# A change to a kernel

A Trainium2 kernel in raw Bass. Each change is traced through the code before it is run; then its result is given, and at the end why.

## The inputs

The reference program's inputs, by name, type and shape:

~~~text
x: float32 [8, 112, 512]
ctx_1024: float32 [8, 375, 256]
L0_attn_wq: float32 [512, 512]
L0_attn_wk: float32 [512, 512]
L0_attn_wv: float32 [512, 512]
L0_attn_wo: float32 [512, 512]
L0_xattn_Wq: float32 [512, 2048]
L0_xattn_Wk: float32 [256, 2048]
L0_xattn_Wv: float32 [256, 2048]
L0_xattn_Wo: float32 [2048, 512]
L0_xattn_gq: float32 [128]
L0_xattn_gk: float32 [128]
L0_ffn_gate_w: float32 [8, 512]
L0_ffn_gate_bias: float32 [8]
L0_ffn_shared_gw: float32 [1408, 512]
L0_ffn_shared_dw: float32 [512, 704]
L0_ffn_up_w: float32 [8, 704, 512]
L0_ffn_down_w: float32 [8, 512, 352]
~~~

## The kernel

This version passes the check below. Parts that the changes do not touch are left out, as marked.

~~~python
from contextlib import ExitStack
import concourse.bass as bass
from concourse import mybir
F32 = mybir.dt.float32
F32R = mybir.dt.float32r
U32 = mybir.dt.uint32
ALU = mybir.AluOpType
ACT = mybir.ActivationFunctionType
AX_X = mybir.AxisListType.X
P = 128
BANK = 512
B, T, D = 8, 112, 512
TOK = B * T
DC = D // P
HALF = B // 2
# ... lines 16 to 21 left out
QUADS = SA_HEADS // QUAD
SA_SCALE = float(SA_DH) ** -0.5
XA_HEADS, XA_DH = 16, 128
KV, CD = 375, 256
CC = CD // P
KT_N = 3
KT = KV // KT_N
KVP = KV + 1
PAIRS = XA_HEADS // 2
PW = 2 * XA_DH
# ... lines 32 to 37 left out
TILES = TOK // P
UNIT_W = DC * 2 * HID + HC * D
# ... lines 40 to 42 left out
def hold(eng, sem, i, per, n):
    if isinstance(i, int) and i * per + n <= 0:
        return
    eng.wait_ge(sem, i * per + n)
# ... lines 47 to 54 left out
def round_high(pool, hi, raw, zero):
    zeros = zero[0:raw.shape[0], 0:1]
    if len(raw.shape) == 3:
        zeros = zeros.unsqueeze(2)
    return pool.tensor_tensor(hi, raw, zeros.broadcast_to(list(raw.shape)), ALU.add)
def three_products(pe, out, st_hi, st_lo, mv_hi, mv_lo, first, last):
    pe.matmul(out, st_hi, mv_hi, start=first, stop=False)
    pe.matmul(out, st_lo, mv_hi, start=False, stop=False)
    return pe.matmul(out, st_hi, mv_lo, start=False, stop=last)
def layer_norm_stages(env, sem, x, rows, tiles, groups=1):
# ... lines 65 to 85 left out
def turn_stages(nc, env, sem, norm_done, banks):
    resid, hi, lo, ident = env["resid"], env["xT_hi"], env["xT_lo"], env["ident"]
# ... lines 88 to 98 left out
    def low(dve, b):
        dve.wait_ge(sem["turn_hi"], b + 1)
        dve.tensor_tensor(lo[:, :, b * T:(b + 1) * T], views[b % 2], hi[:, :, b * T:(b + 1) * T].bitcast(F32),
                          ALU.subtract).then_inc(sem["turn_lo"], 1)
# ... lines 103 to 109 stand in the diff
    ctx_hi, ctx_lo = env["ctx_hi"], env["ctx_lo"]
    ln_stat = layer_norm_stages(env, env["self_norm"], resid, T, B)[0]
    with ExitStack() as es:
        def sb(name, shape, dt=F32):
            return es.enter_context(nc.sbuf_tensor("sa_" + name, shape, dt))
        def ps(name, shape):
            return es.enter_context(nc.psum_tensor("sa_" + name, shape, F32))
        xT_raw = sb("xT_raw", [P, DC, TOK])
        ctx_raw = sb("ctx_raw", [P, CC, B // 2 * KV])
        wv_raw = sb("wv_raw", [P, DC, D])
        wv_hi, wv_lo = sb("wv_hi", [P, DC, D], F32R), sb("wv_lo", [P, DC, D], F32R)
        w_raw = sb("w_raw", [P, 3, D])
        w_hi, w_lo = sb("w_hi", [P, 3, D], F32R), sb("w_lo", [P, 3, D], F32R)
        V = sb("V", [P, B, D])
# ... lines 124 to 127 left out
        probsT = sb("probsT", [P, 2, QUAD * T])
        o_nat = sb("o_nat", [P, 2, P])
        oT_hi, oT_lo = sb("oT_hi", [P, 2, T], F32R), sb("oT_lo", [P, 2, T], F32R)
# ... lines 131 to 134 left out
        o_ps = ps("o_ps", [P, BANK])
        y_ps = ps("y_ps", [P, BANK])
        proj_ps = ps("proj_ps", [P, BANK])
# ... lines 138 to 144 stand in the diff
        def split_qk_hi(pool, i, q):
            hold(pool, sem["qk_loaded"], i, 16, 16 * (q + 1))
            hold(pool, sem["proj_ready"], i, 4, 4 * q)
            round_high(pool, w_hi[:, 0:2, :], w_raw[:, 0:2, :], env["zero"]).then_inc(sem["qk_hi_done"], 1)
        def split_wo_hi(pool, i, q):
# ... lines 150 to 155 stand in the diff
                return None
            return 4 * (s // B) + p
        @block.sync
        def _(sp):
# ... lines 160 to 162 left out
            sp.dma_start(w_raw[:, 0:2, :], w_quads[0, :, 0:2, :]).then_inc(sem["qk_loaded"], 16)
            sp.dma_start(w_raw[:, 2, :], w_quads[0, :, 2, :]).then_inc(sem["wo_loaded"], 16)
            sp.dma_start(resid[0:T, :, :], x).then_inc(sem["x_loaded"], 16)
# ... lines 166 to 176 stand in the diff
            pool.memset(mask[:], 0.0).then_inc(sem["consts_set"], 1)
            pool.memset(env["neg_half"][:], -0.5).then_inc(sem["consts_set"], 1)
            pool.memset(env["ones"][:], 1.0).then_inc(sem["consts_set"], 1)
            pool.memset(env["zero"][:], 0.0).then_inc(sem["consts_set"], 1)
# ... lines 181 to 187 left out
            for half in range(2):
                cols = slice(half * (B // 2) * KV, (half + 1) * (B // 2) * KV)
                pool.wait_ge(sem["ctx_loaded"], 16 * (half + 1))
                round_high(pool, ctx_hi[:, :, cols], ctx_raw[:], env["zero"]).then_inc(sem["ctx_hi_done"], 1)
                pool.wait_ge(sem["ctx_hi_done"], half + 1)
                pool.tensor_tensor(ctx_lo[:, :, cols], ctx_raw[:], ctx_hi[:, :, cols].bitcast(F32),
                                   ALU.subtract).then_inc(sem["ctx_lo_done"], 1)
            def slot(s, i):
                if s % B == 5 and s // B + 1 < QUADS:
# ... lines 197 to 202 stand in the diff
            for c in range(DC):
                act.wait_ge(sem[f"wv_{c}_loaded"], 16)
                act.copy(wv_hi[:, c, :], wv_raw[:, c, :]).then_inc(sem["wv_hi_done"], 1)
# ... lines 206 to 208 left out
                act.wait_ge(sem["v_ready"], b + 1)
                act.copy(V[0:T, b, :], scores_ps[0:T, b % QUAD, :]).then_inc(sem["v_copied"], 1)
# ... lines 211 to 220 left out
                    hold(act, sem["oT_ready"], i, B, u + 1)
                    hold(act, sem["y_ready"], i, B, u - 1)
                    act.copy(oT_hi[:, u % 2, :], o_ps[:, 0:T]).then_inc(sem["oT_hi_done"], 1)
                u = s - 2
                if 0 <= u < N:
                    hold(act, sem["probsT_ready"], i, B, u + 1)
                    hold(act, sem["o_ready"], i, B, u - 1)
# ... lines 228 to 234 left out
                    hold(act, sem["probsT_ready"], i, B, u - 3)
# ... lines 236 to 245 left out
                                  ALU.subtract).then_inc(sem["wv_lo_done"], 1)
                dve.wait_ge(sem["xT_hi_done"], c + 1)
                dve.tensor_tensor(xT_lo[:, c, :], xT_raw[:, c, :], xT_hi[:, c, :].bitcast(F32),
                                  ALU.subtract).then_inc(sem["xT_lo_done"], 1)
# ... lines 250 to 264 left out
                    hold(dve, sem["oT_hi_done"], i, B, u + 1)
                    dve.tensor_tensor(oT_lo[:, u % 2, :], o_ps[:, 0:T], oT_hi[:, u % 2, :].bitcast(F32),
                                      ALU.subtract).then_inc(sem["oT_lo_done"], 1)
# ... lines 268 to 288 left out
                    hold(dve, sem["o_ready"], i, B, u + 1)
                    hold(dve, sem["inv_ready"], i, B, u + 1)
                    hold(dve, sem["oT_ready"], i, B, u - 1)
# ... lines 292 to 294 left out
                                      ALU.mult).then_inc(sem["o_scaled"], 1)
                u = s - 4
                if u >= 0:
                    hold(dve, sem["y_ready"], i, B, u + 1)
                    hold(dve, sem["y_added"], i, B, u)
                    dve.tensor_tensor(resid[0:T, u % B, :], resid[0:T, u % B, :], y_ps[0:T, :],
                                      ALU.add).then_inc(sem["y_added"], 1)
# ... lines 302 to 304 left out
                        dve.wait_ge(sem["y_added"], u + 1)
# ... lines 306 to 308 left out
        def _(pe):
            for start in range(0, B, QUAD):
                for c in range(DC):
                    pe.wait_ge(sem["wv_lo_done"], c + 1)
                    pe.wait_ge(sem["xT_lo_done"], c + 1)
                    for b in range(start, start + QUAD):
                        if start and c == 0:
                            pe.wait_ge(sem["v_copied"], b - QUAD + 1)
# ... lines 317 to 320 left out
                            mm.then_inc(sem["v_ready"], 1)
            def project(i, p):
                hold(pe, sem["qk_lo_done"], i, 1, p // 4 + 1)
                hold(pe, sem["proj_copied"], i, 4, p)
                g = p // 2 % 2
                for c in range(DC):
                    w = slice(c * P, (c + 1) * P)
                    mm = three_products(pe, proj_ps[:, 0:HT], w_hi[:, p % 2, w], w_lo[:, p % 2, w],
                                        xT_hi[:, c, g * HT:(g + 1) * HT], xT_lo[:, c, g * HT:(g + 1) * HT],
                                        c == 0, c == DC - 1)
                mm.then_inc(sem["proj_ready"], 1)
            project(0, 0)
            project(0, 1)
            pe.wait_ge(sem["v_copied"], B)
            pe.wait_ge(sem["consts_set"], 7)
            def slot(s, i):
                u = s - 4
                if u >= 0:
                    hold(pe, sem["o_scaled"], i, B, u + 1)
                    pe.transpose(o_ps[:, 0:T], o_nat[0:T, u % 2, :], ident[0:T, 0:T]).then_inc(sem["oT_ready"], 1)
# ... lines 341 to 355 left out
                    mm.then_inc(sem["probsT_ready"], 1)
# ... lines 357 to 362 left out
                    hold(pe, sem["oT_lo_done"], i, B, u)
# ... lines 364 to 367 left out
                    mm.then_inc(sem["o_ready"], 1)
                u = s - 4
                if u >= 0:
                    hold(pe, sem["wo_lo_done"], i, 1, u // B + 1)
                    hold(pe, sem["oT_lo_done"], i, B, u + 1)
                    hold(pe, sem["y_added"], i, B, u)
                    three_products(pe, y_ps[0:T, :], oT_hi[:, u % 2, :], oT_lo[:, u % 2, :], w_hi[:, 2, :], w_lo[:, 2, :],
# ... lines 375 to 382 stand in the diff
    ln_power, ln_apply = layer_norm_stages(env, env["self_norm"], resid, T, B)[1:]
    next_stat = layer_norm_stages(env, env["cross_norm"], resid, T, B)[0]
    with ExitStack() as es:
        def sb(name, shape, dt=F32):
            return es.enter_context(nc.sbuf_tensor("xa_" + name, shape, dt))
        def ps(name, shape):
            return es.enter_context(nc.psum_tensor("xa_" + name, shape, F32))
        wq_raw, wk_raw, wv_raw, wo_raw = (sb("wq_raw", [P, DC, PW]), sb("wk_raw", [P, CC, PW]),
                                          sb("wv_raw", [P, CC, PW]), sb("wo_raw", [P, 2, D]))
        wq_hi, wq_lo = sb("wq_hi", [P, DC, PW], F32R), sb("wq_lo", [P, DC, PW], F32R)
        wk_hi, wk_lo = sb("wk_hi", [P, CC, PW], F32R), sb("wk_lo", [P, CC, PW], F32R)
        wv_hi, wv_lo = sb("wv_hi", [P, CC, PW], F32R), sb("wv_lo", [P, CC, PW], F32R)
        wo_hi, wo_lo = sb("wo_hi", [P, 2, D], F32R), sb("wo_lo", [P, 2, D], F32R)
# ... lines 396 to 398 left out
        q_ms, q_scale = sb("q_ms", [P, 2, 2, HALF]), sb("q_scale", [P, 2, 2, HALF])
        k_sq, k_hat = sb("k_sq", [P, KT_N * PW]), sb("k_hat", [P, KT_N * PW])
# ... lines 401 to 424 stand in the diff
        def split_hi(pool, i, q, name, raw, hi, done, per, count):
            hold(pool, sem[name + "_loaded"], i, 16, 16 * (q + 1))
            hold(pool, sem[done], i, per, count)
            round_high(pool, hi[:], raw[:], env["zero"]).then_inc(sem[name + "_hi_done"], 1)
        def split_lo(dve, i, q, name, raw, hi, lo):
# ... lines 430 to 444 stand in the diff
                     (wq_raw, "wq", slice(0, 4 * PW)), (wo_raw, "wo", slice(8 * PW, 12 * PW)))
            for raw, name, cols in loads:
# ... lines 447 to 458 stand in the diff
            pool.memset(kT_lo[:, :, KV:KVP].bitcast(F32), 0.0).then_inc(sem["pads_set"], 1)
# ... lines 460 to 466 stand in the diff
                               ALU.mult).then_inc(sem["gain_ready"], 1)
            def query_scale(i, k):
                g = k % 2
                hold(pool, sem["qms_done"], i, 2, k + 1)
                hold(pool, sem["exp_done"], i, 2 * B, B * (k - 1))
# ... lines 472 to 479 stand in the diff
                    pool.tensor_tensor(k_ms[0:KT, :], k_ss[0:KT, :], sum_eps[0:KT, :], ALU.add).then_inc(sem["kms_done"], 1)
                    hold(pool, sem["kms_done"], i, B, u + 1)
# ... lines 482 to 490 stand in the diff
                u = s - 1
                if 0 <= u < N:
                    hold(pool, sem["inv_done"], i, B, u + 1)
# ... lines 494 to 501 stand in the diff
                if s == 0:
# ... lines 503 to 505 left out
        def _(act):
            def queries_out(i, p):
                g, h = p // 2 % 2, p % 2
                hold(act, sem["q_ready"], i, 4, p + 1)
                act.activation(qT_hi[:, h, g * HT:(g + 1) * HT], y_ps[:, 0:HT], ACT.Copy,
                               scale=gain[:, 0:1]).then_inc(sem["q_hi_done"], 1)
                if h == 0:
# ... lines 513 to 539 stand in the diff
                    hold(act, sem["probsT_ready"], i, B, u - 1)
                    for h in range(2):
                        act.activation(probs[0:T, u % 2, h, :], scores_ps[0:T, h, 0:KV], ACT.Exp,
# ... lines 543 to 557 stand in the diff
                if s == 0:
# ... lines 559 to 563 left out
            run_slots(act, slot, HEAD, LAG, PAIRS)
        @block.vector
# ... lines 566 to 572 stand in the diff
                hold(dve, sem["q_sq_done"], i, 4, p + 1)
                dve.scalar_tensor_tensor(out=qT_lo[:, h, cols], in0=y_ps[:, 0:HT], scalar=gain[:, 0:1],
                                         in1=qT_hi[:, h, cols].bitcast(F32), op0=ALU.mult,
                                         op1=ALU.subtract).then_inc(sem["q_lo_done"], 1)
            def mean_squares(i, k):
                hold(dve, sem["qss_ready"], i, 2, k + 1)
                hold(dve, sem["q_scale_done"], i, 2, k - 1)
# ... lines 580 to 599 stand in the diff
                    dve.tensor_tensor(resid[0:T, u % B, :], resid[0:T, u % B, :], y_ps[0:T, :],
                                      ALU.add).then_inc(sem["y_added"], 1)
                    if u >= N - B:
                        dve.wait_ge(sem["y_added"], u + 1)
# ... lines 604 to 619 stand in the diff
                    hold(dve, sem["bias_ready"], i, B, u)
                    dve.tensor_reduce(row_max[0:T, u % 2, :], scores_ps[0:T, :, 0:KV], AX_X, ALU.max).then_inc(sem["max_done"], 1)
# ... lines 622 to 624 left out
                    dve.scalar_tensor_tensor(out=bias[0:T, u % 2, :], in0=row_max[0:T, u % 2, :], scalar=-1.0,
                                             in1=q_scale[0:T, u % B // HALF, :, u % HALF], op0=ALU.mult,
# ... lines 627 to 651 stand in the diff
                k = squares_after(s)
                if k is not None:
# ... lines 654 to 664 left out
        def _(pe):
            def project(out, u, tile, w_hi, w_lo):
                cols = slice(u % B * KV + tile * KT, u % B * KV + (tile + 1) * KT)
                for c in range(CC):
                    mm = three_products(pe, out, ctx_hi[:, c, cols], ctx_lo[:, c, cols], w_hi[:, c, :], w_lo[:, c, :],
                                        c == 0, c == CC - 1)
                return mm
            def queries(i, p):
                g, h = p // 2 % 2, p % 2
                hold(pe, sem["wq_lo_done"], i, 1, p // 4 + 1)
                hold(pe, sem["q_lo_done"], i, 4, p)
                for c in range(DC):
                    w = slice(h * XA_DH, (h + 1) * XA_DH)
                    mm = three_products(pe, y_ps[:, 0:HT], wq_hi[:, c, w], wq_lo[:, c, w],
                                        xT_hi[:, c, g * HT:(g + 1) * HT], xT_lo[:, c, g * HT:(g + 1) * HT],
                                        c == 0, c == DC - 1)
                mm.then_inc(sem["q_ready"], 1)
            def sum_squares(i, k):
                hold(pe, sem["q_sq_done"], i, 4, 2 * k + 2)
                hold(pe, sem["q_lo_done"], i, 4, 2 * k + 2)
                for h in range(2):
                    for b in range(HALF):
                        at = h * HALF + b
# ... lines 688 to 693 stand in the diff
                    hold(pe, sem["wk_lo_done"], i, 1, u // B + 1)
# ... lines 695 to 725 stand in the diff
                    hold(pe, sem["q_lo_done"], i, 4, 4 * (u // B) + 2 * (u % B // HALF) + 2)
                    hold(pe, sem["exp_done"], i, 2 * B, 2 * u)
                    cols = slice(u % B * T, (u % B + 1) * T)
# ... lines 729 to 733 left out
                if 0 <= u < N:
                    hold(pe, sem["probs_done"], i, B, u + 1)
# ... lines 736 to 767 stand in the diff
                        turn(pe, b)
                    pe.wait_ge(sem["turn_lo"], B)
                    queries(0, 0)
# ... lines 771 to 777 stand in the diff
                if k is not None:
# ... lines 779 to 781 left out
def experts(nc, env, gateT, gate_bias, w_units, sorted_x, sorted_y, out):
# ... lines 783 to 786 left out
    RING = 3
    with ExitStack() as es:
        def sb(name, shape, dt=F32):
            return es.enter_context(nc.sbuf_tensor("ex_" + name, shape, dt))
        def ps(name, shape):
            return es.enter_context(nc.psum_tensor("ex_" + name, shape, F32))
        rows = sb("rows", [P, TILES, D])
        raw = sb("raw", [P, RING, UNIT_W])
# ... lines 795 to 806 left out
        before, every = sb("before", [P, P]), sb("every", [P, P])
# ... lines 808 to 819 left out
        y_ps = ps("y_ps", [P, 2, BANK])
        turn_ps = ps("turn_ps", [P, 2, BANK])
# ... lines 822 to 828 left out
        sem = {n: es.enter_context(nc.semaphore("ex_" + n)) for n in names + LN_SEMS + TURN_SEMS}
# ... lines 830 to 853 left out
                    sp.wait_ge(sem["y_ready"], downs_before(u - RING + 1))
# ... lines 855 to 902 left out
            round_high(pool, gate_hi[:], gate_w[:], env["zero"]).then_inc(sem["gate_hi_done"], 1)
# ... lines 904 to 932 left out
                    pool.wait_ge(sem["y_ready"], TILES)
                round_high(pool, h_hi[0:m, c, cols], h_full[0:m, k % 2, :], env["zero"]).then_inc(sem["h_hi_done"], 1)
# ... lines 935 to 981 left out
                    act.wait_ge(sem["y_ready"], TILES)
# ... lines 983 to 1094 left out
                dve.wait_ge(sem["y_ready"], n + 1)
# ... lines 1096 to 1103 left out
                dve.wait_ge(sem["y_ready"], n + 1)
# ... lines 1105 to 1158 left out
        def _(pe):
# ... lines 1160 to 1213 left out
                mm.then_inc(sem["y_ready"], 1)
# ... lines 1215 to 1248 left out
                mm.then_inc(sem["y_ready"], 1)
# ... lines 1250 to 1274 left out
            for k in range(1, UPS):
# ... lines 1276 to 1284 stand in the diff
        env = {
            "resid": sb("resid", [P, B, D]),
            "xT_hi": sb("xT_hi", [P, DC, TOK], F32R),
            "xT_lo": sb("xT_lo", [P, DC, TOK], F32R),
            "ident": sb("ident", [P, P]),
            "neg_half": sb("neg_half", [P, 8]),
            "ones": sb("ones", [P, 2]),
            "zero": sb("zero", [P, 1]),
            "ln_stats": sb("ln_stats", [P, B, 6]),
            "ln_mv": sb("ln_mv", [P, B, 2]),
            "ln_rstd": sb("ln_rstd", [P, B]),
        }
        for norm in ("self_norm", "cross_norm"):
            env[norm] = {n: es.enter_context(nc.semaphore(f"{norm}_{n}")) for n in LN_SEMS}
# ... lines 1299 to 1306 stand in the diff
    import concourse.bacc as bacc
# ... lines 1308 to 1312 left out
    ctx = a["ctx_1024"]
# ... lines 1314 to 1320 left out
        cols = slice(q * PW, (q + 1) * PW)
# ... lines 1322 to 1334 left out
    arrays = {
# ... lines 1336 to 1341 stand in the diff
        "gains": np.stack([a["L0_xattn_gq"], a["L0_xattn_gk"]], axis=1),
        "gateT": chunks(a["L0_ffn_gate_w"].T),
# ... lines 1344 to 1353 left out
~~~

## The check

Each version is built for the chip and then run in the instruction-level simulator with its race detector on. The run must end, and the outputs must be finite and agree with the reference within bounds. A version can fail by a data race, a semaphore race, a deadlock, NaN or inf, wrong values, a read of memory that it has not written, or a refusal by the build. The simulator fills memory that was never written with NaN and refuses most reads of bytes that still belong to an earlier tile.

## Change 1, to the kernel above

~~~diff
--- before.py
+++ after.py
@@ -103,7 +103,7 @@
     return turn, high, low
 LN_SEMS = ["ln_stat", "ln_mean", "ln_eps", "ln_pow", "ln_done"]
 TURN_SEMS = ["turned", "turn_hi", "turn_lo"]
-def self_attention(nc, env, xT, x, ctxT, wvT, w_quads):
+def self_attention(nc, env, xT, x, ctxT, ctx_nat, wvT, w_quads, ctx_split):
     LAG, HEAD = 4, 5
     N = QUADS * B
     resid, xT_hi, xT_lo, ident = env["resid"], env["xT_hi"], env["xT_lo"], env["ident"]
@@ -138,7 +138,8 @@
         names = """x_loaded qk_loaded wo_loaded ctx_loaded xT_hi_done xT_lo_done wv_hi_done wv_lo_done
             consts_set ctx_hi_done ctx_lo_done v_ready v_copied proj_ready proj_copied qk_hi_done qk_lo_done wo_hi_done
             wo_lo_done scores_ready masked_done max_ready negmax_ready exp_done probsT_ready probsT_copied o_ready inv_ready
-            o_scaled oT_ready oT_hi_done oT_lo_done y_ready y_added""".split()
+            o_scaled oT_ready oT_hi_done oT_lo_done y_ready y_added
+            nat_loaded nat_hi_done nat_lo_done nat_stored""".split()
         names += [f"{array}_{c}_loaded" for array in ("wv", "xT") for c in range(DC)]
         sem = {n: es.enter_context(nc.semaphore("sa_" + n)) for n in names}
         block = es.enter_context(nc.Block())
@@ -150,6 +151,17 @@
             hold(pool, sem["wo_loaded"], i, 16, 16 * (q + 1))
             hold(pool, sem["y_ready"], i, B, B * q)
             round_high(pool, w_hi[:, 2, :], w_raw[:, 2, :], env["zero"]).then_inc(sem["wo_hi_done"], 1)
+        flat, spare = xT_raw[:].rearrange("p c t -> p (c t)"), wv_raw[:].rearrange("p c n -> p (c n)")
+        NAT = 2 * KT_N * CD
+        def nat(view, lo):
+            return view[0:KT, lo:lo + NAT].rearrange("p (b n) -> p b n", b=2)
+        nat_raw, nat_hi, nat_lo = nat(flat, 0), nat(flat, NAT).bitcast(F32R), nat(spare, 0).bitcast(F32R)
+        def split_nat(pool, i, r):
+            hold(pool, sem["nat_loaded"], i, 16, 16 * (r + 1))
+            hold(pool, sem["nat_stored"], i, 32, 32 * r)
+            round_high(pool, nat_hi, nat_raw, env["zero"]).then_inc(sem["nat_hi_done"], 1)
+            hold(pool, sem["nat_hi_done"], i, 1, r + 1)
+            pool.tensor_tensor(nat_lo, nat_raw, nat_hi.bitcast(F32), ALU.subtract).then_inc(sem["nat_lo_done"], 1)
         def proj_in(s):
             p = {1: 2, 2: 3, 6: 4, 7: 5}.get(s % B)
             if p is None or 4 * (s // B) + p >= 4 * QUADS:
@@ -166,11 +178,24 @@
             sp.dma_start(ctx_raw[:], ctxT[:, :, 0:B // 2 * KV]).then_inc(sem["ctx_loaded"], 16)
             sp.wait_ge(sem["ctx_lo_done"], 1)
             sp.dma_start(ctx_raw[:], ctxT[:, :, B // 2 * KV:B * KV]).then_inc(sem["ctx_loaded"], 16)
+            def load_nat(r):
+                sp.dma_start(nat_raw, ctx_nat[r]).then_inc(sem["nat_loaded"], 16)
+            def store_nat(r):
+                sp.dma_start(ctx_split[r, :, 0], nat_hi.bitcast(F32)).then_inc(sem["nat_stored"], 16)
+                sp.dma_start(ctx_split[r, :, 1], nat_lo.bitcast(F32)).then_inc(sem["nat_stored"], 16)
+            sp.wait_ge(sem["xT_lo_done"], DC)
+            load_nat(0)
             with sp.Fori(1, QUADS) as q:
                 sp.wait_ge(sem["qk_lo_done"], q)
                 sp.dma_start(w_raw[:, 0:2, :], w_quads[q, :, 0:2, :]).then_inc(sem["qk_loaded"], 16)
+                sp.wait_ge(sem["nat_lo_done"], q)
+                store_nat(q - 1)
+                load_nat(q)
                 sp.wait_ge(sem["wo_lo_done"], q)
                 sp.dma_start(w_raw[:, 2, :], w_quads[q, :, 2, :]).then_inc(sem["wo_loaded"], 16)
+            sp.wait_ge(sem["nat_lo_done"], QUADS)
+            store_nat(QUADS - 1)
+            sp.wait_ge(sem["nat_stored"], 32 * QUADS)
         @block.gpsimd
         def _(pool):
             pool.memset(ident[:], 0.0).then_inc(sem["consts_set"], 1)
@@ -197,6 +222,10 @@
                     split_qk_hi(pool, i, s // B + 1)
                 if s % B == 4 and s // B >= 1:
                     split_wo_hi(pool, i, s // B)
+                if s % B == 7 and s // B < QUADS:
+                    if s < B:
+                        pool.wait_ge(sem["wv_lo_done"], DC)
+                    split_nat(pool, i, s // B)
             run_slots(pool, slot, HEAD, LAG, QUADS)
         @block.scalar
         def _(act):
@@ -375,8 +404,8 @@
                                    True, True).then_inc(sem["y_ready"], 1)
             run_slots(pe, slot, HEAD, LAG, QUADS)
     return sorted(handle.num for handle in sem.values())
-def cross_attention(nc, env, w_pairs, gains, ended):
-    LAG, HEAD = 3, 3
+def cross_attention(nc, env, w_pairs, gains, ctx_split, ended):
+    LAG, HEAD = 5, 5
     N = PAIRS * B
     resid, xT_hi, xT_lo, ident = env["resid"], env["xT_hi"], env["xT_lo"], env["ident"]
     ctx_hi, ctx_lo = env["ctx_hi"], env["ctx_lo"]
@@ -401,24 +430,26 @@
         k_ss, k_ms, k_inv = sb("k_ss", [P, 2 * KT_N]), sb("k_ms", [P, 2 * KT_N]), sb("k_inv", [P, 2 * KT_N])
         sum_eps = sb("sum_eps", [P, 2 * KT_N])
         kT_hi, kT_lo = sb("kT_hi", [P, 2, KVP], F32R), sb("kT_lo", [P, 2, KVP], F32R)
-        V = sb("V", [P, 4, KT_N * PW])
+        nat = sb("nat", [P, 2, 2, KT_N * CD], F32R)
         probs = sb("probs", [P, 2, 2, KV])
-        probsT = sb("probsT", [P, 2, 2, KT_N * T])
-        oT_hi, oT_lo = sb("oT_hi", [P, 2, 2, T], F32R), sb("oT_lo", [P, 2, 2, T], F32R)
+        probsT_hi, probsT_lo = sb("probsT_hi", [P, 2, KT_N * T], F32R), sb("probsT_lo", [P, 2, KT_N * T], F32R)
+        cT_hi, cT_lo = sb("cT_hi", [P, CC, 2, 2 * T], F32R), sb("cT_lo", [P, CC, 2, 2 * T], F32R)
+        oT_hi, oT_lo = sb("oT_hi", [P, 2, 2 * T], F32R), sb("oT_lo", [P, 2, 2 * T], F32R)
         row_max, bias = sb("row_max", [P, 2, 2]), sb("bias", [P, 2, 2])
         row_sum, inv_sum = sb("row_sum", [P, 2, 2]), sb("inv_sum", [P, 2, 2])
         k01_ps = ps("k01_ps", [P, BANK])
-        kv2_ps = ps("kv2_ps", [P, BANK])
-        v01_ps = ps("v01_ps", [P, BANK])
+        k2_ps = ps("k2_ps", [P, BANK])
+        c_ps = ps("c_ps", [P, BANK])
         turn_ps = ps("turn_ps", [P, 2, BANK])
         scores_ps = ps("scores_ps", [P, 2, BANK])
         y_ps = ps("y_ps", [P, BANK])
         names = """wq_loaded wk_loaded wv_loaded wo_loaded gains_loaded gain_ready pads_set
             wq_hi_done wq_lo_done wk_hi_done wk_lo_done wv_hi_done wv_lo_done wo_hi_done wo_lo_done
             q_ready q_hi_done q_sq_done q_lo_done qss_ready qms_done q_scale_done
-            k_ready k_sq_done kss_done kms_done kinv_done khat_done v_ready v_copied
+            k_ready k_sq_done kss_done kms_done kinv_done khat_done
             kT_ready kT_hi_done kT_lo_done scores_ready max_done bias_ready exp_done inv_done probs_done
-            probsT_ready probsT_0_done probsT_1_done o_ready oT_hi_done oT_lo_done y_ready y_added""".split()
+            probsT_ready probsT_hi_done probsT_lo_done c_ready cT_hi_done cT_lo_done o_ready oT_hi_done oT_lo_done
+            y_ready y_added nat_0_loaded nat_1_loaded""".split()
         sem = {n: es.enter_context(nc.semaphore("xa_" + n)) for n in names + TURN_SEMS}
         turn, turn_high, turn_low = turn_stages(nc, env, sem, env["self_norm"]["ln_done"], [scores_ps[:, 0], scores_ps[:, 1]])
         block = es.enter_context(nc.Block())
@@ -430,15 +461,21 @@
             hold(dve, sem[name + "_hi_done"], i, 1, q + 1)
             dve.tensor_tensor(lo[:], raw[:], hi[:].bitcast(F32), ALU.subtract).then_inc(sem[name + "_lo_done"], 1)
         def proj_after(s):
-            p = {1: 2, 2: 3, 5: 4, 6: 5}.get(s % B)
+            p = {1: 2, 3: 3, 5: 4, 7: 5}.get(s % B)
             if p is None or 4 * (s // B) + p >= 4 * PAIRS:
                 return None
             return 4 * (s // B) + p
         def squares_after(s):
-            k = {3: 1, 7: 2}.get(s % B)
-            if k is None or 2 * (s // B) + k >= 2 * PAIRS:
+            k = {0: 0, 4: 1}.get(s % B)
+            if s == 0 or k is None or 2 * (s // B) + k >= 2 * PAIRS:
                 return None
             return 2 * (s // B) + k
+        def joined_in(s):
+            if s % 2 or s < 4 or s - 3 >= N:
+                return None
+            return (s - 4) // 2
+        c_view = c_ps[:, 0:CC * 2 * T].rearrange("p (c h t) -> p c h t", c=CC, h=2)
+        o_view = y_ps[:, 0:4 * T].rearrange("p (h t) -> p h t", h=2)
         @block.sync
         def _(sp):
             loads = ((wk_raw, "wk", slice(4 * PW, 6 * PW)), (wv_raw, "wv", slice(6 * PW, 8 * PW)),
@@ -447,12 +484,28 @@
                 sp.dma_start(raw[:].rearrange("p a n -> p (a n)"), w_pairs[0, :, cols]).then_inc(sem[name + "_loaded"], 16)
                 if name == "wq":
                     sp.dma_start(gain_in[:], gains).then_inc(sem["gains_loaded"], 16)
+            def load_nat(b, i, u):
+                if u >= 2:
+                    hold(sp, sem["c_ready"], i, B, u - 1)
+                sp.dma_start(nat[0:KT, b % 2].bitcast(F32), ctx_split[b // 2, :, :, b % 2, :]).then_inc(sem[f"nat_{b % 2}_loaded"], 16)
+            def load_weights(q, name):
+                raw, cols = {name: (raw, cols) for raw, name, cols in loads}[name]
+                sp.wait_ge(sem[name + "_lo_done"], q)
+                sp.dma_start(raw[:].rearrange("p a n -> p (a n)"), w_pairs[q, :, cols]).then_inc(sem[name + "_loaded"], 16)
+            load_nat(0, 0, 0)
+            load_nat(1, 0, 1)
             sp.sem_clear(range(ended[0], ended[-1] + 1))
-            with sp.Fori(1, PAIRS) as q:
-                for raw, name, cols in loads[2:3] + loads[0:2] + loads[3:4]:
-                    sp.wait_ge(sem[name + "_lo_done"], q)
-                    sp.dma_start(raw[:].rearrange("p a n -> p (a n)"),
-                                 w_pairs[q, :, cols]).then_inc(sem[name + "_loaded"], 16)
+            with sp.Fori(0, PAIRS - 1) as i:
+                load_weights(i + 1, "wq")
+                load_weights(i + 1, "wk")
+                load_nat(2, i, 2)
+                load_weights(i + 1, "wv")
+                load_nat(3, i, 3)
+                load_weights(i + 1, "wo")
+                for u in range(4, B + 2):
+                    load_nat(u % B, i, u)
+            for u in range(N - B + 2, N):
+                load_nat(u % B, 0, u)
         @block.gpsimd
         def _(pool):
             pool.memset(kT_hi[:, :, KV:KVP].bitcast(F32), 0.0).then_inc(sem["pads_set"], 1)
@@ -460,7 +513,6 @@
             pool.memset(sum_eps[:], XA_DH * RMS_EPS).then_inc(sem["pads_set"], 1)
             ln_power(pool)
             split_hi(pool, 0, 0, "wk", wk_raw, wk_hi, "k_ready", B, 0)
-            split_hi(pool, 0, 0, "wv", wv_raw, wv_hi, "v_ready", 2 * B, 0)
             split_hi(pool, 0, 0, "wq", wq_raw, wq_hi, "q_ready", 4, 0)
             pool.wait_ge(sem["gains_loaded"], 16)
             pool.tensor_scalar(gain[:], gain_in[:, 0:1], gain_in[:, 1:2], XA_SCALE * XA_DH, ALU.mult,
@@ -472,8 +524,14 @@
                 pool.tensor_tensor(q_scale[0:T, g], q_ms[0:T, g], env["neg_half"][0:T, 0:2 * HALF].rearrange(
                     "p (a b) -> p a b", a=2), ALU.pow).then_inc(sem["q_scale_done"], 1)
             def slot(s, i):
-                if s % B == 0 and 1 <= s // B < PAIRS:
-                    split_hi(pool, i, s // B, "wv", wv_raw, wv_hi, "v_ready", 2 * B, 2 * B * (s // B))
+                if s % B == 5 and s // B + 1 < PAIRS:
+                    q = s // B + 1
+                    split_hi(pool, i, q, "wq", wq_raw, wq_hi, "q_ready", 4, 4 * q)
+                    split_lo(pool, i, q, "wq", wq_raw, wq_hi, wq_lo)
+                if s % B == 3 and s // B < PAIRS:
+                    split_hi(pool, i, s // B, "wv", wv_raw, wv_hi, "o_ready", HALF, HALF * (s // B))
+                if s % B == 4 and s // B < PAIRS:
+                    split_hi(pool, i, s // B, "wo", wo_raw, wo_hi, "y_ready", B, B * (s // B))
                 u = s
                 if u < N:
                     hold(pool, sem["kss_done"], i, B, u + 1)
@@ -482,9 +540,6 @@
                     hold(pool, sem["khat_done"], i, 2 * B, 2 * u)
                     pool.tensor_tensor(k_inv[0:KT, :], k_ms[0:KT, :], env["neg_half"][0:KT, 0:2 * KT_N],
                                        ALU.pow).then_inc(sem["kinv_done"], 1)
-                if s % B == 3 and s // B + 1 < PAIRS:
-                    q = s // B + 1
-                    split_hi(pool, i, q, "wq", wq_raw, wq_hi, "q_ready", 4, 4 * q)
                 if s % B == 7 and s // B + 1 < PAIRS:
                     q = s // B + 1
                     split_hi(pool, i, q, "wk", wk_raw, wk_hi, "k_ready", 2 * B, 2 * B * q)
@@ -494,8 +549,6 @@
                     pool.tensor_tensor(probs[0:T, u % 2], probs[0:T, u % 2],
                                        inv_sum[0:T, u % 2, :].unsqueeze(2).broadcast_to([T, 2, KV]),
                                        ALU.mult).then_inc(sem["probs_done"], 1)
-                if s % B == 2 and s // B < PAIRS:
-                    split_hi(pool, i, s // B, "wo", wo_raw, wo_hi, "y_ready", B, B * (s // B))
                 k = squares_after(s)
                 if k is not None:
                     query_scale(i, k)
@@ -513,27 +566,30 @@
                     hold(act, sem["qss_ready"], i, 2, p // 2)
                 act.activation(q_sq[:, h, :], y_ps[:, 0:HT], ACT.Square).then_inc(sem["q_sq_done"], 1)
             def slot(s, i):
+                u = s - 3
+                if 0 <= u < N:
+                    hold(act, sem["c_ready"], i, B, u + 1)
+                    if u % 2 == 0:
+                        hold(act, sem["o_ready"], i, HALF, u // 2)
+                    act.copy(cT_hi[:, :, :, u % 2 * T:(u % 2 + 1) * T], c_view).then_inc(sem["cT_hi_done"], 1)
                 u = s
                 if u < N:
                     hold(act, sem["k_ready"], i, 2 * B, 2 * u + 1)
                     hold(act, sem["kss_done"], i, B, u)
                     act.activation(k_sq[0:KT, 0:2 * PW], k01_ps[0:KT, :], ACT.Square).then_inc(sem["k_sq_done"], 1)
-                    hold(act, sem["k_ready"], i, 2 * B, 2 * u + 2)
-                    act.activation(k_sq[0:KT, 2 * PW:3 * PW], kv2_ps[0:KT, 0:PW], ACT.Square).then_inc(sem["k_sq_done"], 1)
                 u = s - 1
                 if 0 <= u < N:
                     hold(act, sem["kT_ready"], i, B, u + 1)
                     act.copy(kT_hi[:, :, 0:KV], turn_ps[:, :, 0:KV]).then_inc(sem["kT_hi_done"], 1)
                 u = s
                 if u < N:
-                    hold(act, sem["v_ready"], i, 2 * B, 2 * u + 1)
-                    hold(act, sem["o_ready"], i, B, u - 3)
-                    act.copy(V[0:KT, u % 4, 0:2 * PW], v01_ps[0:KT, :]).then_inc(sem["v_copied"], 1)
+                    hold(act, sem["k_ready"], i, 2 * B, 2 * u + 2)
+                    act.activation(k_sq[0:KT, 2 * PW:3 * PW], k2_ps[0:KT, 0:PW], ACT.Square).then_inc(sem["k_sq_done"], 1)
                 u = s - 2
                 if 0 <= u < N:
                     hold(act, sem["probsT_ready"], i, B, u + 1)
-                    hold(act, sem["o_ready"], i, B, u - 1)
-                    act.copy(probsT[0:KT, u % 2, 0, :], turn_ps[0:KT, 0, 0:KT_N * T]).then_inc(sem["probsT_0_done"], 1)
+                    hold(act, sem["c_ready"], i, B, u)
+                    act.copy(probsT_hi[0:KT], turn_ps[0:KT, :, 0:KT_N * T]).then_inc(sem["probsT_hi_done"], 1)
                 u = s - 1
                 if 0 <= u < N:
                     hold(act, sem["bias_ready"], i, B, u + 1)
@@ -543,15 +599,11 @@
                                        bias=bias[0:T, u % 2, h:h + 1],
                                        scale=q_scale[0:T, u % B // HALF, h, u % HALF:u % HALF + 1],
                                        accum_out=row_sum[0:T, u % 2, h:h + 1]).then_inc(sem["exp_done"], 1)
-                u = s
-                if u < N:
-                    hold(act, sem["v_ready"], i, 2 * B, 2 * u + 2)
-                    act.copy(V[0:KT, u % 4, 2 * PW:3 * PW], kv2_ps[0:KT, PW:2 * PW]).then_inc(sem["v_copied"], 1)
-                u = s - 2
-                if 0 <= u < N:
-                    hold(act, sem["o_ready"], i, B, u + 1)
-                    hold(act, sem["y_ready"], i, B, u - 1)
-                    act.copy(oT_hi[:, u % 2], turn_ps[:, :, 0:T]).then_inc(sem["oT_hi_done"], 1)
+                j = joined_in(s)
+                if j is not None:
+                    hold(act, sem["o_ready"], i, HALF, j + 1)
+                    hold(act, sem["y_ready"], i, B, 2 * j)
+                    act.copy(oT_hi[:], o_view).then_inc(sem["oT_hi_done"], 1)
                 p = proj_after(s)
                 if p is not None:
                     queries_out(i, p)
@@ -566,7 +618,6 @@
         def _(dve):
             ln_apply(dve)
             split_lo(dve, 0, 0, "wk", wk_raw, wk_hi, wk_lo)
-            split_lo(dve, 0, 0, "wv", wv_raw, wv_hi, wv_lo)
             def queries_out(i, p):
                 g, h = p // 2 % 2, p % 2
                 cols = slice(g * HT, (g + 1) * HT)
@@ -580,20 +631,18 @@
                 dve.tensor_scalar(q_ms[0:T, k % 2].rearrange("p a b -> p (a b)"), y_ps[0:T, 0:2 * HALF], XA_DH * RMS_EPS,
                                   None, ALU.add).then_inc(sem["qms_done"], 1)
             def slot(s, i):
-                if s % B == 0 and 1 <= s // B < PAIRS:
-                    split_lo(dve, i, s // B, "wv", wv_raw, wv_hi, wv_lo)
-                u = s
-                if u < N:
-                    hold(dve, sem["k_sq_done"], i, 2 * B, 2 * u + 2)
-                    hold(dve, sem["kms_done"], i, B, u)
-                    dve.tensor_reduce(k_ss[0:KT, :], k_sq[0:KT, :].rearrange("p (a d) -> p a d", d=XA_DH), AX_X,
-                                      ALU.add).then_inc(sem["kss_done"], 1)
+                u = s - 3
+                if 0 <= u < N:
+                    hold(dve, sem["cT_hi_done"], i, B, u + 1)
+                    part = slice(u % 2 * T, (u % 2 + 1) * T)
+                    dve.tensor_tensor(cT_lo[:, :, :, part], c_view, cT_hi[:, :, :, part].bitcast(F32),
+                                      ALU.subtract).then_inc(sem["cT_lo_done"], 1)
                 u = s - 1
                 if 0 <= u < N:
                     hold(dve, sem["kT_hi_done"], i, B, u + 1)
                     dve.tensor_tensor(kT_lo[:, :, 0:KV], turn_ps[:, :, 0:KV], kT_hi[:, :, 0:KV].bitcast(F32),
                                       ALU.subtract).then_inc(sem["kT_lo_done"], 1)
-                u = s - 3
+                u = s - 5
                 if 0 <= u < N:
                     hold(dve, sem["y_ready"], i, B, u + 1)
                     hold(dve, sem["y_added"], i, B, u)
@@ -604,16 +653,10 @@
                         next_stat(dve, u % B)
                 u = s
                 if u < N:
-                    hold(dve, sem["kinv_done"], i, B, u + 1)
-                    hold(dve, sem["kT_ready"], i, B, u)
-                    dve.tensor_tensor(k_hat[0:KT, 0:2 * PW].rearrange("p (a d) -> p a d", d=XA_DH),
-                                      k01_ps[0:KT, :].rearrange("p (a d) -> p a d", d=XA_DH),
-                                      k_inv[0:KT, 0:4].unsqueeze(2).broadcast_to([KT, 4, XA_DH]),
-                                      ALU.mult).then_inc(sem["khat_done"], 1)
-                    dve.tensor_tensor(k_hat[0:KT, 2 * PW:3 * PW].rearrange("p (a d) -> p a d", d=XA_DH),
-                                      kv2_ps[0:KT, 0:PW].rearrange("p (a d) -> p a d", d=XA_DH),
-                                      k_inv[0:KT, 4:6].unsqueeze(2).broadcast_to([KT, 2, XA_DH]),
-                                      ALU.mult).then_inc(sem["khat_done"], 1)
+                    hold(dve, sem["k_sq_done"], i, 2 * B, 2 * u + 2)
+                    hold(dve, sem["kms_done"], i, B, u)
+                    dve.tensor_reduce(k_ss[0:KT, :], k_sq[0:KT, :].rearrange("p (a d) -> p a d", d=XA_DH), AX_X,
+                                      ALU.add).then_inc(sem["kss_done"], 1)
                 u = s - 1
                 if 0 <= u < N:
                     hold(dve, sem["scores_ready"], i, B, u + 1)
@@ -627,25 +670,36 @@
                                              op1=ALU.mult).then_inc(sem["bias_ready"], 1)
                 u = s - 2
                 if 0 <= u < N:
-                    hold(dve, sem["probsT_ready"], i, B, u + 1)
-                    hold(dve, sem["o_ready"], i, B, u - 1)
-                    dve.tensor_copy(probsT[0:KT, u % 2, 1, :], turn_ps[0:KT, 1, 0:KT_N * T]).then_inc(sem["probsT_1_done"], 1)
-                if s % B == 3 and s // B + 1 < PAIRS:
-                    split_lo(dve, i, s // B + 1, "wq", wq_raw, wq_hi, wq_lo)
-                if s % B == 7 and s // B + 1 < PAIRS:
-                    split_lo(dve, i, s // B + 1, "wk", wk_raw, wk_hi, wk_lo)
+                    hold(dve, sem["probsT_hi_done"], i, B, u + 1)
+                    dve.tensor_tensor(probsT_lo[0:KT], turn_ps[0:KT, :, 0:KT_N * T], probsT_hi[0:KT].bitcast(F32),
+                                      ALU.subtract).then_inc(sem["probsT_lo_done"], 1)
+                u = s
+                if u < N:
+                    hold(dve, sem["kinv_done"], i, B, u + 1)
+                    hold(dve, sem["kT_ready"], i, B, u)
+                    dve.tensor_tensor(k_hat[0:KT, 0:2 * PW].rearrange("p (a d) -> p a d", d=XA_DH),
+                                      k01_ps[0:KT, :].rearrange("p (a d) -> p a d", d=XA_DH),
+                                      k_inv[0:KT, 0:4].unsqueeze(2).broadcast_to([KT, 4, XA_DH]),
+                                      ALU.mult).then_inc(sem["khat_done"], 1)
+                    dve.tensor_tensor(k_hat[0:KT, 2 * PW:3 * PW].rearrange("p (a d) -> p a d", d=XA_DH),
+                                      k2_ps[0:KT, 0:PW].rearrange("p (a d) -> p a d", d=XA_DH),
+                                      k_inv[0:KT, 4:6].unsqueeze(2).broadcast_to([KT, 2, XA_DH]),
+                                      ALU.mult).then_inc(sem["khat_done"], 1)
                 u = s - 1
                 if 0 <= u < N:
                     hold(dve, sem["exp_done"], i, 2 * B, 2 * (u + 1))
                     hold(dve, sem["probs_done"], i, B, u - 1)
                     dve.reciprocal(inv_sum[0:T, u % 2, :], row_sum[0:T, u % 2, :]).then_inc(sem["inv_done"], 1)
-                u = s - 2
-                if 0 <= u < N:
-                    hold(dve, sem["oT_hi_done"], i, B, u + 1)
-                    dve.tensor_tensor(oT_lo[:, u % 2], turn_ps[:, :, 0:T], oT_hi[:, u % 2].bitcast(F32),
-                                      ALU.subtract).then_inc(sem["oT_lo_done"], 1)
-                if s % B == 2 and s // B < PAIRS:
+                if s % B == 3 and s // B < PAIRS:
+                    split_lo(dve, i, s // B, "wv", wv_raw, wv_hi, wv_lo)
+                if s % B == 4 and s // B < PAIRS:
                     split_lo(dve, i, s // B, "wo", wo_raw, wo_hi, wo_lo)
+                if s % B == 7 and s // B + 1 < PAIRS:
+                    split_lo(dve, i, s // B + 1, "wk", wk_raw, wk_hi, wk_lo)
+                j = joined_in(s)
+                if j is not None:
+                    hold(dve, sem["oT_hi_done"], i, HALF, j + 1)
+                    dve.tensor_tensor(oT_lo[:], o_view, oT_hi[:].bitcast(F32), ALU.subtract).then_inc(sem["oT_lo_done"], 1)
                 p = proj_after(s)
                 if p is not None:
                     queries_out(i, p)
@@ -688,6 +742,27 @@
                         mm = pe.matmul(y_ps[0:T, at:at + 1], q_sq[:, h, b * T:(b + 1) * T], env["ones"][:, 0:1],
                                        start=True, stop=True)
                 mm.then_inc(sem["qss_ready"], 1)
+            def context_of(u, i):
+                hold(pe, sem["probsT_lo_done"], i, B, u + 1)
+                hold(pe, sem[f"nat_{u % 2}_loaded"], i, 16 * HALF, 16 * (u // 2 + 1))
+                hold(pe, sem["cT_lo_done"], i, B, u)
+                for c in range(CC):
+                    for t in range(KT_N):
+                        at = slice(t * CD + c * P, t * CD + (c + 1) * P)
+                        cols = slice(t * T, (t + 1) * T)
+                        mm = three_products(pe, c_view[:, c], nat[0:KT, u % 2, 0, at], nat[0:KT, u % 2, 1, at],
+                                            probsT_hi[0:KT, :, cols], probsT_lo[0:KT, :, cols], t == 0, t == KT_N - 1)
+                mm.then_inc(sem["c_ready"], 1)
+            def join(s, i, j):
+                hold(pe, sem["wv_lo_done"], i, 1, j // HALF + 1)
+                hold(pe, sem["cT_lo_done"], i, B, 2 * j + 2)
+                hold(pe, sem["y_added"], i, B, s - 4)
+                for h in range(2):
+                    w = slice(h * XA_DH, (h + 1) * XA_DH)
+                    for c in range(CC):
+                        mm = three_products(pe, o_view[:, h], wv_hi[:, c, w], wv_lo[:, c, w], cT_hi[:, c, h], cT_lo[:, c, h],
+                                            c == 0, c == CC - 1)
+                mm.then_inc(sem["o_ready"], 1)
             def slot(s, i):
                 u = s
                 if u < N:
@@ -695,31 +770,28 @@
                     hold(pe, sem["khat_done"], i, 2 * B, 2 * u)
                     project(k01_ps[0:KT, 0:PW], u, 0, wk_hi, wk_lo)
                     project(k01_ps[0:KT, PW:2 * PW], u, 1, wk_hi, wk_lo).then_inc(sem["k_ready"], 1)
-                    hold(pe, sem["v_copied"], i, 2 * B, 2 * u)
-                    project(kv2_ps[0:KT, 0:PW], u, 2, wk_hi, wk_lo).then_inc(sem["k_ready"], 1)
                 u = s - 1
                 if 0 <= u < N:
                     hold(pe, sem["khat_done"], i, 2 * B, 2 * u + 2)
-                    hold(pe, sem["oT_lo_done"], i, B, u - 1)
+                    hold(pe, sem["probsT_lo_done"], i, B, u - 1)
                     for h in range(2):
                         for t in range(KT_N):
                             at = (2 * t + h) * XA_DH
                             mm = pe.transpose(turn_ps[:, h, t * KT:(t + 1) * KT], k_hat[0:KT, at:at + XA_DH], ident[0:KT, 0:KT])
                     mm.then_inc(sem["kT_ready"], 1)
-                u = s - 3
+                u = s - 5
                 if 0 <= u < N:
                     hold(pe, sem["wo_lo_done"], i, 1, u // B + 1)
-                    hold(pe, sem["oT_lo_done"], i, B, u + 1)
+                    hold(pe, sem["oT_lo_done"], i, HALF, u // 2 + 1)
                     read_out(s, i)
+                    part = slice(u % 2 * T, (u % 2 + 1) * T)
                     for h in range(2):
-                        mm = three_products(pe, y_ps[0:T, :], oT_hi[:, u % 2, h, :], oT_lo[:, u % 2, h, :], wo_hi[:, h, :],
+                        mm = three_products(pe, y_ps[0:T, :], oT_hi[:, h, part], oT_lo[:, h, part], wo_hi[:, h, :],
                                             wo_lo[:, h, :], h == 0, h == 1)
                     mm.then_inc(sem["y_ready"], 1)
                 u = s
                 if u < N:
-                    hold(pe, sem["wv_lo_done"], i, 1, u // B + 1)
-                    project(v01_ps[0:KT, 0:PW], u, 0, wv_hi, wv_lo)
-                    project(v01_ps[0:KT, PW:2 * PW], u, 1, wv_hi, wv_lo).then_inc(sem["v_ready"], 1)
+                    project(k2_ps[0:KT, 0:PW], u, 2, wk_hi, wk_lo).then_inc(sem["k_ready"], 1)
                 u = s - 1
                 if 0 <= u < N:
                     hold(pe, sem["kT_lo_done"], i, B, u + 1)
@@ -736,32 +808,25 @@
                     if s - 1 < N:
                         hold(pe, sem["kT_lo_done"], i, B, u + 2)
                     else:
-                        hold(pe, sem["oT_lo_done"], i, B, u)
+                        hold(pe, sem["probsT_lo_done"], i, B, u)
                     for h in range(2):
                         for t in range(KT_N):
                             mm = pe.transpose(turn_ps[0:KT, h, t * T:(t + 1) * T], probs[0:T, u % 2, h, t * KT:(t + 1) * KT],
                                               ident[0:T, 0:T])
                     mm.then_inc(sem["probsT_ready"], 1)
-                u = s
-                if u < N:
-                    hold(pe, sem["khat_done"], i, 2 * B, 2 * u + 2)
-                    project(kv2_ps[0:KT, PW:2 * PW], u, 2, wv_hi, wv_lo).then_inc(sem["v_ready"], 1)
+                p, k, j = proj_after(s), squares_after(s), joined_in(s)
+                if p is not None:
+                    hold(pe, sem["y_added"], i, B, s - 4)
+                    queries(i, p)
+                if j is not None:
+                    join(s, i, j)
                 u = s - 2
                 if 0 <= u < N:
-                    hold(pe, sem["v_copied"], i, 2 * B, 2 * u + 2)
-                    for h in range(2):
-                        hold(pe, sem[f"probsT_{h}_done"], i, B, u + 1)
-                        for t in range(KT_N):
-                            at = (2 * t + h) * XA_DH
-                            mm = pe.matmul(turn_ps[:, h, 0:T], V[0:KT, u % 4, at:at + XA_DH],
-                                           probsT[0:KT, u % 2, h, t * T:(t + 1) * T], start=(t == 0), stop=(t == KT_N - 1))
-                    mm.then_inc(sem["o_ready"], 1)
-                p, k = proj_after(s), squares_after(s)
-                if p is not None:
-                    hold(pe, sem["y_added"], i, B, s - 2)
-                    queries(i, p)
+                    context_of(u, i)
                 if k is not None:
-                    hold(pe, sem["y_added"], i, B, s - 2)
+                    hold(pe, sem["y_added"], i, B, s - 4)
+                    if j is not None:
+                        hold(pe, sem["oT_lo_done"], i, HALF, j + 1)
                     sum_squares(i, k)
                 if s == 0:
                     for b in range(B):
@@ -771,7 +836,7 @@
                     queries(0, 1)
                     sum_squares(0, 0)
             def read_out(s, i):
-                hold(pe, sem["y_added"], i, B, s - 3)
+                hold(pe, sem["y_added"], i, B, s - 5)
                 p, k = proj_after(s - 1), squares_after(s - 1)
                 if p is not None:
                     hold(pe, sem["q_lo_done"], i, 4, p + 1)
@@ -1276,9 +1341,10 @@
                 dense_up(k, UPS + NB)
             for t in range(TILES):
                 dense_down(1, t, TILES + NB)
-def decoder_layer(nc, xT, x, ctxT, wvT, w_quads, w_pairs, gains, gateT, gate_bias, w_units, out):
+def decoder_layer(nc, xT, x, ctxT, ctx_nat, wvT, w_quads, w_pairs, gains, gateT, gate_bias, w_units, out):
     sorted_x = nc.dram_tensor("sorted_x", (SLOT_TILES * P, D), F32, kind="Internal").ap()
     sorted_y = nc.dram_tensor("sorted_y", (SLOT_TILES * P, D), F32, kind="Internal").ap()
+    ctx_split = nc.dram_tensor("ctx_split", (B // 2, KT, 2, 2, KT_N * CD), F32, kind="Internal").ap()
     with ExitStack() as es:
         def sb(name, shape, dt=F32):
             return es.enter_context(nc.sbuf_tensor(name, shape, dt))
@@ -1299,8 +1365,8 @@
         with ExitStack() as ctx_es:
             for name in ("ctx_hi", "ctx_lo"):
                 env[name] = ctx_es.enter_context(nc.sbuf_tensor(name, [P, CC, B * KV], F32R))
-            ended = self_attention(nc, env, xT, x, ctxT, wvT, w_quads)
-            cross_attention(nc, env, w_pairs, gains, ended)
+            ended = self_attention(nc, env, xT, x, ctxT, ctx_nat, wvT, w_quads, ctx_split)
+            cross_attention(nc, env, w_pairs, gains, ctx_split, ended)
         experts(nc, env, gateT, gate_bias, w_units, sorted_x, sorted_y, out)
 def kernel(**inputs):
     import numpy as np
@@ -1336,6 +1402,7 @@
         "xT": chunks(x.reshape(TOK, D).T),
         "x_rows": x.transpose(1, 0, 2),
         "ctxT": chunks(ctx.reshape(B * KV, CD).T),
+        "ctx_nat": ctx.reshape(B // 2, 2, KT_N, KT, CD).transpose(0, 3, 1, 2, 4).reshape(B // 2, KT, 2, KT_N * CD),
         "wvT": chunks(a["L0_attn_wv"].T),
         "w_quads": np.stack(quads),
         "w_pairs": np.stack(pairs),
~~~

### Trace

1. Hunks in order.
- Self-attention signature and four semaphores: `nat_loaded nat_hi_done nat_lo_done nat_stored`.
- Views `nat_raw`, `nat_hi` over `xT_raw`, `nat_lo` over `wv_raw`; `split_nat`.
- SP: `load_nat`, `store_nat`, final wait. Pool slot s%8==7: `split_nat`.
- Cross-attention: LAG and HEAD 3 to 5; `V` becomes `nat`; `probsT_hi/lo`, `cT_hi/lo`; `oT` holds two batches; banks `kv2_ps`, `v01_ps` become `k2_ps`, `c_ps`.
- New slots for queries, squares and joins; SP load order; Pool takes the `wq` low part; ACT, DVE and PE slots reordered; `context_of`, `join`, `read_out`.
- `ctx_split` in DRAM, `ctx_nat` host array.

2. Overlays. `NAT` = 2·3·256 = 1536. `xT_raw` has 4·896 = 3584 floats, and two views need 3072. `wv_raw` has 2048, one view needs 1536. Can the load land on live `xT_raw`? SP does `sp.wait_ge(sem["xT_lo_done"], DC)` first, and each DVE low part waited for `xT_hi_done`. The Pool write to `nat_hi` follows `nat_loaded`, so it is ordered too. `nat_lo` follows `pool.wait_ge(sem["wv_lo_done"], DC)`. Closed.

3. Rounds in self-attention. With 128-wide quads over D = 512, QUADS is 4, matching B//2. r=0 at slot 7: waits `nat_loaded` 16, `nat_stored` 0. SP at q=1 waits `nat_lo_done` 1, stores 0, loads 1. r=1 at slot 15 waits `nat_loaded` 32 and `nat_stored` 32. Can 32 be met by a mixture? Only two stores have been issued by then; store 1 needs `nat_lo_done` 2. The Trainium skill's DMA page says only the full count means the data landed, and the full count is what is awaited. r=3 is slot 31; SP ends with 128. Does the SP order starve a weight? `wo` for q=1 is loaded after slot 7's split and used at slot 12; `qk` for q=2 is loaded before the `nat_lo_done` wait. No cycle.

4. DRAM layout. `ctx_split[r, :, 0]` is [125, 2, 768], equal to `nat_hi`. Cross reads `ctx_split[b // 2, :, :, b % 2, :]`, [125, 2, 768] as (hi/lo, n), into `nat[0:KT, b % 2]`. Writer before reader: `sp.wait_ge(sem["nat_stored"], 32 * QUADS)` on the same queue. Host transpose (0,3,1,2,4) gives row, batch, tile, CD; `at = t*CD + c*P` agrees. Every load is F32 on both sides, so no casting DMA arises.

5. Matmul shapes. `context_of`: stationary [125,128], moving [125,2,112], out `c_view[:, c]` [128,2,112]. `c_ps` holds 448 of 512 columns. Groups c=0 and c=1 run one after the other, so a later start only clears bits of a finished group. `join`: stationary `wv_hi[:, c, w]`, moving `cT_hi[:, c, h]` of 224 columns, `o_view` 448 columns. The algebra wvᵀ(ctxᵀp) equals the old Vᵀp. `y`: 112 stationary columns, 512 moving. The DVE and ACT operands have three free dimensions, and the tensor_tensor layout takes 3-D patterns; each DVE subtract has one PSUM input. Pool's new operands are all SBUF.

6. Are eight banks kept? k01, k2, c, turn 2, scores 2, y: eight. SBUF in cross grows by `cT`, 2·2·2·224·4 = 7168 bytes; the known total is about 195,000 bytes against about 212,800.

7. `nat` ring. Unit u loads into u%2 after `c_ready` u−1, which is context u−2 complete. Trip i=0: units 2 to 9; i=6: 50 to 57; tail 58 to 63. `nat_0_loaded` waits 16·(u//2+1), with one load in flight per semaphore. SP cycle: before unit 3 it waits `wv_lo_done` 1 (slot 3), before unit 4 `wo_lo_done` 1 (slot 4); context 3 is in slot 5 and context 4 in slot 6. At i=1, `wq_lo_done` 2 comes in slot 5 and `wk_lo_done` 2 in slot 7. Closed.

8. Weight splits. `wq` q=1, slot 5, waits `q_ready` 4; queries p=3 is in slot 3, and p=4 in slot 5 waits `wq_lo_done` 2. `wv` q=1, slot 11, waits `o_ready` 4; join 3 is in slot 10 and join 4 in slot 12. `wo` q=1, slot 12, waits `y_ready` 8; y of unit 7 is in slot 12. Can Pool, blocked there at the slot's start, block that matmul? It needs `oT_lo_done` 4 (slot 10), `y_added` 7 and slot-11 queries, and the preceding transposes need `khat_done` of slot 11. No cycle. Last trips: slots 59 and 60 serve pair 7.

9. `turn_ps`. Transposes of k at slot s wait `probsT_lo_done` s−2, covering unit s−3 of the previous slot. Probability transposes wait `kT_lo_done` s. In the tail, the else branch waits `probsT_lo_done` u. Closed.

10. `c_ps`, `cT`, `probsT`. Context u waits `cT_lo_done` u. `probsT_hi` is rewritten after `c_ready` u, and the low part follows the high. `cT` even half waits `o_ready` u//2: u=2 in slot 5 waits join 0, slot 4. Join j waits `cT_lo_done` 2j+2; units 62 and 63 are ready at slot 66, where `joined_in(66)` gives 31. y of 62 and 63 are slots 67, 68, within LAG 5.

11. `y_ps`. Queries are odd slots, joins even, squares slots 0 and 4. Does join 0 in slot 4 overwrite slot 3's queries, since no `read_out` runs there? It waits `cT_lo_done` 2, a DVE instruction of slot 4 placed after DVE's slot-3 `queries_out`, whose low part waited for `q_sq_done`; DVE is strict FIFO. Ordered. Slot 1 queries after slot 0 squares: PE has waited `kT_lo_done` 1, again behind `mean_squares`. Join then squares: `oT_lo_done` j+1. Squares then y in slot 5: `read_out` computes k from s−1; its hold is left out. y after join: `oT_lo_done` u//2+1. Join after y: `y_added` s−4.

12. `oT` single buffer: ACT waits `y_ready` 2j; y of 2j−1 is earlier in the same PE slot. `q_sq`: p=4 waits `qss_ready` 2, squares k=1 in slot 4; p=6 in slot 9 waits 3, slot 8. `qT` first half rewritten from slot 5, last used in slot 4; second half from slot 9, last used in slot 8. `q_scale` k=2 waits `exp_done` 8, slot 4, and unit 8's bias is slot 9.

13. Queue cycles. ACT slot: cT, k01 square, kT, k2 square, probsT, exp, oT, queries. DVE: cT, kT, add, k_ss, max, bias, probsT, k_hat, inverse, splits, oT, queries, squares. PE: k01, transposes, y, k2, scores, probs transposes, queries or join, context, squares. Each wait points earlier in the same slot or to a previous one: `k_hat` needs `kinv_done`, Pool needs `kss_done`, DVE's k_ss needs ACT's k2 square, PE's k2 precedes scores. `k2_ps` is rewritten behind `khat_done` 2u. Acyclic.

14. HEAD 5 with LAG 5 makes every looped count non-negative: slot 5 gives u = 0 for y. `run_slots` itself is left out. `ended` takes the four new semaphores, all idle: SP awaited the stores' count of 128 and Pool the loads. The allocator is unseen; seven names more in all.

15. Weighing: no fault was found. The riskiest new access is join 0 onto `y_ps` in slot 4, closed by `hold(pe, sem["cT_lo_done"], i, B, 2 * j + 2)` with DVE order. Residual risk lies in the left-out hold of `read_out` and in builder rules. The forecast is a pass.

Verdict before the run: it passes the check (chance of passing: 83 in 100).

### Result

The version passed the check. It also gave the right result on a Trainium2 chip.

## Why change 1 passed

A near version deadlocked:

~~~text
DeadlockException: Deadlock detected!
simulate(): machine quiescent with 31 timeline(s) still parked — deadlock:
  core 0 I-1859: parked on SemWait { wait: SyncWait { sync_type: semaphore, id: 196, ant_name: Some("xa_c_ready"), wait_mode: sem_ge_imm, wait_value: Some(60), wait_reg: None }, receive_overhead_ns: 0 }
  core 0 I-2047: parked on SemWait { wait: SyncWait { sync_type: semaphore, id: 156, ant_name: Some("xa_wq_loaded"), wait_mode: sem_ge_reg, wait_value: None, wait_reg: Some("Pool_tmp_2043") }, receive_overhead_ns: 8 }
[cut]
~~~

From that version to this one:

~~~diff
--- before.py
+++ after.py
@@ -525,4 +525,8 @@
                     "p (a b) -> p a b", a=2), ALU.pow).then_inc(sem["q_scale_done"], 1)
             def slot(s, i):
+                if s % B == 5 and s // B + 1 < PAIRS:
+                    q = s // B + 1
+                    split_hi(pool, i, q, "wq", wq_raw, wq_hi, "q_ready", 4, 4 * q)
+                    split_lo(pool, i, q, "wq", wq_raw, wq_hi, wq_lo)
                 if s % B == 3 and s // B < PAIRS:
                     split_hi(pool, i, s // B, "wv", wv_raw, wv_hi, "o_ready", HALF, HALF * (s // B))
@@ -537,7 +541,4 @@
                     pool.tensor_tensor(k_inv[0:KT, :], k_ms[0:KT, :], env["neg_half"][0:KT, 0:2 * KT_N],
                                        ALU.pow).then_inc(sem["kinv_done"], 1)
-                if s % B == 4 and s // B + 1 < PAIRS:
-                    q = s // B + 1
-                    split_hi(pool, i, q, "wq", wq_raw, wq_hi, "q_ready", 4, 4 * q)
                 if s % B == 7 and s // B + 1 < PAIRS:
                     q = s // B + 1
@@ -700,6 +701,4 @@
                     hold(dve, sem["oT_hi_done"], i, HALF, j + 1)
                     dve.tensor_tensor(oT_lo[:], o_view, oT_hi[:].bitcast(F32), ALU.subtract).then_inc(sem["oT_lo_done"], 1)
-                if s % B == 4 and s // B + 1 < PAIRS:
-                    split_lo(dve, i, s // B + 1, "wq", wq_raw, wq_hi, wq_lo)
                 p = proj_after(s)
                 if p is not None:
~~~

It passes because the `wq` split stands at `s % B == 5`, the first looped slot under HEAD 5. `s // B + 1 < PAIRS` tests the Python slot number once, when the body is written; the trip is added only inside `hold`. `run_slots` is left out. The 69 slots and the message fit 5 head slots, 7 trips over slots 5 to 12, and a tail from 61. Slot 5 then gives q = 1 + i, last 7. In the tail, slot 61 gives 8 and the guard drops it.

The near version split at `s % B == 4`. Slot 4 is in the head. Slot 12 is in the loop, where the guard sees 2 < 8 and passes, so q = 2 + i. The last trip, slot 60, gives q = 8. `hold(pool, sem[name + "_loaded"], i, 16, 16 * (q + 1))` then wants 144, while eight loads give 128.

This matches the register wait on `xa_wq_loaded`. DVE's split in slot 60 likely waits for the missing high part. PE then ends slot 60 with context 58, so `c_ready` stops at 59. SP's tail load of unit 61 wants 60, the immediate wait printed.

The deciding rule comes from the code: a guard on the template slot that bounds q must hold for every trip. `wo` at slot 12 is safe, since its q is 1 + i.

The trace in hindsight. The forecast was right. The real risk was closed only in part. Step 8 followed `wq` for q=1 and wrote "slots 59 and 60 serve pair 7", which covers `wv` and `wo`; the last looped `wq` split, slot 53 with q = 7, was not run. Step 14 checked only that looped counts stay non-negative, not that the template guard keeps q below 8. Step 6's total of about 195,000 bytes, step 11's `read_out` hold and step 14's view of `run_slots` rested on left-out lines. The pass settles the space, the semaphore count and that hold for the simulator; the chip run gave the right result.

To carry over. When a step in a slot loop is moved or the head length changes, find which template slots the loop repeats and work out q in the last trip. A Python guard on the template slot does not stop a load wait that exceeds the loads issued.
